# A change to a kernel

A Trainium2 kernel in raw Bass. Each change is traced through the code before it is run; then its result is given, and at the end why.

## The inputs

From the reference program:

~~~python
kernel_name = 'mk_sandwich_d1_jaxref_r4_3758f4'
_drawn_inputs = setup_inputs
def setup_inputs(seed: int=0):
    np.random.seed(seed)
    _w = jnp.asarray
    def _L0_attn_setup():
        import jax, jax.numpy as jnp
        import numpy as np
        H_HEADS = 16
        SEG = 64
        EPS = 1e-06
        key = jax.random.key(seed)
        ks = jax.random.split(key, 6)
        B, T, D = (2, 1024, 256)
        sc = 1.0 / np.sqrt(D)
        return {'x': jax.random.normal(ks[0], (B, T, D), jnp.float32), 'norm_w': jnp.ones((D,), jnp.float32), 'Wq': jax.random.normal(ks[1], (D, D), jnp.float32) * sc, 'Wk': jax.random.normal(ks[2], (D, D), jnp.float32) * sc, 'Wv': jax.random.normal(ks[3], (D, D), jnp.float32) * sc, 'Wo': jax.random.normal(ks[4], (D, D), jnp.float32) * sc, 'Wu': jax.random.normal(ks[5], (D, D), jnp.float32) * sc}
    _L0_attn_in = _L0_attn_setup()
    def _L0_ffn_setup():
        import jax, jax.numpy as jnp
        import numpy as np
        H = 256
        I = 256
        E = 16
        K = 4
        LIMIT = 7.0
        ALPHA = 1.702
        EPS = 1e-05
        key = jax.random.key(seed)
        ks = jax.random.split(key, 8)
        x = jax.random.normal(ks[0], (2, 128, H), dtype=jnp.float32)
        norm_scale = jnp.ones((H,), dtype=jnp.float32)
        wg = jax.random.normal(ks[1], (H, E), dtype=jnp.float32) * 0.02
        bg = jax.random.normal(ks[2], (E,), dtype=jnp.float32) * 0.02
        w1 = jax.random.normal(ks[3], (E, H, 2 * I), dtype=jnp.float32) * 0.02
        b1 = jax.random.normal(ks[4], (E, 2 * I), dtype=jnp.float32) * 0.02
        w2 = jax.random.normal(ks[5], (E, I, H), dtype=jnp.float32) * 0.02
        b2 = jax.random.normal(ks[6], (E, H), dtype=jnp.float32) * 0.02
        return {'x': x, 'norm_scale': norm_scale, 'wg': wg, 'bg': bg, 'w1': w1, 'b1': b1, 'w2': w2, 'b2': b2}
    _L0_ffn_in = _L0_ffn_setup()
    _d = {'L0_attn_x': _L0_attn_in['x'], 'L0_attn_norm_w': _L0_attn_in['norm_w'], 'L0_attn_Wq': _L0_attn_in['Wq'], 'L0_attn_Wk': _L0_attn_in['Wk'], 'L0_attn_Wv': _L0_attn_in['Wv'], 'L0_attn_Wo': _L0_attn_in['Wo'], 'L0_attn_Wu': _L0_attn_in['Wu'], 'L0_ffn_norm_scale': _L0_ffn_in['norm_scale'], 'L0_ffn_wg': _L0_ffn_in['wg'], 'L0_ffn_bg': _L0_ffn_in['bg'], 'L0_ffn_w1': _L0_ffn_in['w1'], 'L0_ffn_b1': _L0_ffn_in['b1'], 'L0_ffn_w2': _L0_ffn_in['w2'], 'L0_ffn_b2': _L0_ffn_in['b2']}
    _x0 = _d['L0_attn_x']
    _d['L0_attn_x'] = jax.random.normal(jax.random.fold_in(jax.random.key(seed), 1), (2, 2048, 256), dtype=_x0.dtype)
    del _x0
    return _d
def setup_inputs(seed=0):
    import zlib
    import numpy as np
    out = dict(_drawn_inputs(seed))
    spreads = {'L0_attn_norm_w': (1.0, 0.2), 'L0_ffn_norm_scale': (1.0, 0.6)}
    factors = {'L0_attn_Wu': 4.224,
     'L0_ffn_wg': 4.835,
     'L0_ffn_bg': 8.0,
     'L0_ffn_w1': 4.676,
     'L0_ffn_b1': 8.0,
     'L0_ffn_w2': 4.537,
     'L0_ffn_b2': 26.988}
    for name, (base, spread) in spreads.items():
        noise = np.random.default_rng([zlib.crc32(name.encode()), seed]).standard_normal(out[name].shape)
        drawn = base * np.exp(spread * noise) if base else spread * noise
        out[name] = jnp.asarray(drawn.astype(out[name].dtype))
    for name, factor in factors.items():
        out[name] = (out[name] * factor).astype(out[name].dtype)
    return out
~~~

## The kernel

This version passes the check below. Parts that the changes do not touch are left out, as marked.

~~~python
from contextlib import ExitStack
import numpy as np
import concourse.bass as bass
from concourse import mybir
P = 128
F32 = mybir.dt.float32
I32 = mybir.dt.int32
U32 = mybir.dt.uint32
BF16 = mybir.dt.bfloat16
ALU = mybir.AluOpType
ACT = mybir.ActivationFunctionType
AX_X = mybir.AxisListType.X
ds = bass.ds
B, T, D = 2, 2048, 256
H, DK, SEG = 16, 16, 64
NT = T // P
NTT = B * NT
NSEG = T // SEG
DC = D // P
G = 4
HV = DK + 1
HG = H // 2
SW = 2 * HG * HV
RING = 6
E, TOPK, INNER = 16, 4, 256
CAP = B * T + P
NBLK = B * T * TOPK // P + E
IDCOL = D + E
ROW = 276
QT4 = 4
NQ = NT // QT4
SEGT = 4
TURNS = [-(-(2 * i + 1) // SEGT) for i in range(NT)]
NTURN = sum(TURNS)
PER_BATCH = 325
CREDIT = 2
LN_EPS, ATT_RMS_EPS, DEN_EPS, FFN_RMS_EPS = 1e-5, 1e-6, 1e-6, 1e-5
LIMIT, ALPHA = 7.0, 1.702
C_IDENT = 0
C_CAUSAL = C_IDENT + P
C_MEANS = C_CAUSAL + SEG
C_SEGMEAN = C_MEANS + P
C_HEADS = C_SEGMEAN + 2
C_SCORE = C_HEADS + HG * HV
C_BEFORE = C_SCORE + NT * (NSEG + 1)
C_IOTA = C_BEFORE + P
C_BASE = C_IOTA + E
C_TOK = C_BASE + E
C_BLK = C_TOK + NTT
C_ALL = C_BLK + 2
def constants():
    c = np.zeros((P, C_ALL), np.float32)
    p = np.arange(P)
    c[:, C_IDENT:C_IDENT + P] = np.eye(P)
    c[:, C_CAUSAL:C_CAUSAL + SEG] = np.arange(SEG)[None] >= (p % SEG)[:, None]
    same = (p[:, None] // SEG) == (p[None] // SEG)
    c[:, C_MEANS:C_MEANS + P] = same * (p[:, None] <= p[None]) / ((p % SEG)[None] + 1.0)
    c[:, C_SEGMEAN:C_SEGMEAN + 2] = (p[:, None] // SEG == np.arange(2)[None]) / float(SEG)
    c[:, C_HEADS:C_HEADS + HG * HV] = (p[:, None] // DK) == (np.arange(HG * HV)[None] // HV)
    score = np.zeros((P, NT, NSEG + 1), np.float32)
    for i in range(NT):
        seg = 2 * i + p // SEG
        score[:, i, :NSEG] = np.where(seg[:, None] > np.arange(NSEG)[None], 0.0, -1e30)
    c[:, C_SCORE:C_BEFORE] = score.reshape(P, -1)
    c[:, C_BEFORE:C_BEFORE + P] = p[:, None] < p[None]
    c[:, C_IOTA:C_IOTA + E] = np.arange(E)
    c[:, C_BASE:C_BASE + E] = np.arange(E) * CAP
    c[:, C_TOK:C_TOK + NTT] = np.arange(NTT)[None] * P + p[:, None]
    c[:, C_BLK:C_BLK + 2] = (np.arange(2)[None] * P + p[:, None]) * P
    fill = np.zeros((P, ROW), np.int32)
    fill[:, IDCOL] = B * T + p
    return c, fill
def program(nc, x_in, norm_w, Wq, Wk, Wv, Wo, Wu, norm_scale, wg, bg, w1, b1, w2, b2,
            const_in, fill_in, out, lists, sums, parts_dram):
    with ExitStack() as ctx:
        def sb(name, shape, dt=F32):
            return ctx.enter_context(nc.sbuf_tensor(name, shape, dt))
        def sem(name):
            return ctx.enter_context(nc.semaphore(name))
        PS = ctx.enter_context(nc.psum_tensor("PS", [P, 8, 512], F32))
        const = sb("const", [P, C_ALL])
        fill = sb("fill", [P, ROW], I32)
        ident = const[:, C_IDENT:C_IDENT + P]
        X2 = sb("X2", [P, NTT, D])
        XO = sb("XO", [P, NT, D])
        arena = sb("arena", [P, 24576])
        PQT = arena[:, 0:4096].rearrange("p (i c t) -> p i c t", i=NT, c=2)
        SB = arena[:, 4096:4096 + NSEG * SW].rearrange("p (n c w) -> p n c w", n=NSEG, c=2)
        W1 = arena[:, 0:16384].rearrange("p (e c n) -> p e c n", e=E, c=DC)
        FS = arena[:, 0:NTT * D].rearrange("p (t d) -> p t d", t=NTT)
        W2 = arena[:, 16384:24576].rearrange("p (e c n) -> p e c n", e=E, c=DC)
        spare = [4096 + NSEG * SW]
        def early(shape):
            n = int(np.prod(shape))
            view = arena[:, spare[0]:spare[0] + n]
            spare[0] += n
            assert spare[0] <= 24576
            names = " ".join("abcd"[:len(shape)])
            return view.rearrange(f"p ({names}) -> p {names}", **dict(zip("abcd", shape)))
        SC = early([NT, NSEG + 1])
        WT = early([DC, 4 * D])
        WoT = early([DC, D])
        Wun = early([DC, D])
        wraw = arena[:, 0:2048].rearrange("p (k c d) -> p k c d", k=4, c=DC)
        nw = sb("nw", [P, DC])
        nsB = sb("nsB", [P, D])
        wgS = sb("wgS", [P, DC, E])
        bgB = sb("bgB", [P, E])
        zeros = early([SW])
        MV = sb("MV", [P, NTT, 2])
        RS = sb("RS", [P, NTT])
        RR = sb("RR", [P, NTT])
        tmpS = sb("tmpS", [P, NTT])
        sqS = sb("sqS", [P, NTT])
        XS = sb("XS", [P, 2, D])
        MT = early([DC, NSEG])
        VM = early([DC, NSEG])
        XT = sb("XT", [P, 2, DC, P])
        MC = sb("MC", [P, 2, D])
        EX = sb("EX", [P, 2, 2 * D])
        RL = sb("RL", [P, 2, 2 * D])
        PF = sb("PF", [P, 2, 2, H, 32])
        V1 = sb("V1", [P, 2, H, HV])
        QT = sb("QT", [P, 2, G, P])
        F2 = early([2, 2, D])
        Q2 = early([2, 2, P])
        KT = early([2, G, P])
        AM = early([2, G * G, SEG]).rearrange("p b (j g) c -> p b j g c", j=G)
        SX = early([4, 2, HG * HV])
        AN = sb("AN", [P, 2, D])
        rden = sb("rden", [P, 2, H])
        ANT = early([2, DC, P])
        SCS = early([2, NSEG + 1])
# ... lines 134 to 137 left out
        NM = sb("NM", [P, NTT])
        LG = sb("LG", [P, QT4, E])
        M8 = sb("M8", [P, QT4, 8])
        I8 = sb("I8", [P, QT4, 8], U32)
        TV = sb("TV", [P, QT4, TOPK])
        TI = sb("TI", [P, QT4, TOPK])
        HN = EX[:].rearrange("p b (k d) -> p (b k) d", d=D)
        XNT = QT[:].rearrange("p b g t -> p (b g t)").rearrange("p (i c t) -> p i c t", i=QT4, c=DC)
        RLf = RL[:].rearrange("p b w -> p (b w)")
        OH = RLf[:, 0:QT4 * TOPK * E].rearrange("p (i j e) -> p i j e", j=TOPK, e=E)
        OT = RLf[:, 256:256 + QT4 * TOPK * E].rearrange("p (i j e) -> p i j e", j=TOPK, e=E)
        ST = RLf[:, 512:512 + 6 * NTT].rearrange("p (t s) -> p t s", t=NTT)
        MK = sb("MK", [P, QT4, E])
# ... lines 151 to 153 left out
        PR = sb("PR", [P, QT4, E])
        CNT = sb("CNT", [P, E])
        POSF = sb("POSF", [P, QT4, TOPK])
        POS = sb("POS", [P, NT, TOPK], I32)
        TOKI = sb("TOKI", [P, NTT], I32)
        RW = sb("RW", [P, NT, ROW])
        XR = RW[:, 0:RING]
        ti32 = sb("ti32", [P, E], I32)
        nb = sb("nb", [P, E])
        cum = sb("cum", [P, E])
        onesE = sb("onesE", [P, E])
        cmp = sb("cmp", [P, 2, E])
        cmq = sb("cmq", [P, 2, E])
        blkE, blkC, blkR = sb("blkE", [P, 2]), sb("blkC", [P, 2]), sb("blkR", [P, 2])
        early_W1 = -(-(4096 + NSEG * SW + NT * (NSEG + 1)) // (DC * 2 * INNER))
        tabE = sb("tabE", [1, NBLK], I32)
        tabR = sb("tabR", [1, NBLK], I32)
        padF = sb("padF", [1, E])
        padR = sb("padR", [1, E], I32)
        b1s = arena[0:E, 6144:6144 + 2 * INNER]
        b2s = arena[0:E, 7168:7168 + D]
        bh = arena[0:E, 2048:2048 + 1152].bitcast(BF16).rearrange("e (k n) -> e k n", k=3)
        bres = arena[0:E, 4096:4096 + 1536].rearrange("e (k n) -> e k n", k=2)
        b1h = XO[0:3].rearrange("k i d -> k (i d)").bitcast(BF16).rearrange("k (e n) -> k e n", e=E)
        b2h = PF[0:3].rearrange("k a b h w -> k (a b h w)").bitcast(BF16).rearrange("k (e n) -> k e n", e=E)
        XRT = QT[:].rearrange("p b g t -> p b (g t)")[:, :, 0:D].rearrange("p b (c t) -> p b c t", c=DC)
        sT = QT[:].rearrange("p b g t -> p b (g t)")[:, :, D:2 * D].rearrange("p b (c t) -> p b c t", c=DC)
        hA, hS = EX[:, :, 0:INNER], EX[:, :, INNER:2 * INNER]
        hB, sS = RL[:, :, 0:INNER], RL[:, :, INNER:2 * INNER]
        YS = AN
# ... lines 184 to 197 left out
        S = {n: sem(n) for n in names}
        h_out = sem("h_stored")
        sc_out = sem("scattered")
        pad_out, table_ready = sem("fill_stored"), sem("table_ready")
        blocks_ready, blocks_T_ready = sem("blocks_ready"), sem("blocks_T_ready")
        w_in = [sem("expert_weights_even"), sem("expert_weights_odd")]
        biasq = sem("bias_parts")
        biasd = sem("bias_moved")
        xr_in = [sem(f"rows_loaded_{k}") for k in range(RING)]
        enames = ("xrT_ready", "xrT_copied", "hid_ready", "lin_ready", "sig_ready", "gate_lin_ready",
                  "s_ready", "sT_ready", "sT_copied", "y_ready", "y_scaled", "sum_added", "result_ready")
        S.update({n: sem(n) for n in enames})
        added = sem("block_added")
        f_in = [sem(f"sums_loaded_{k}") for k in range(4)]
# ... lines 212 to 217 left out
        def met(eng):
            eng.sem_inc(turns, 1)
        def done(eng, name, count):
            eng.wait_ge(S[name], count + CREDIT)
        def inc(ins, name):
            return ins.then_inc(S[name], 1)
# ... lines 224 to 234 left out
        def parts(s, inner):
            if inner:
                return True, True, True, True
            return s + 1 < NT, s < NT, 1 <= s <= NT, 2 <= s
        def store_fill(eng, first, last):
            with eng.Fori(first // 4, last // 4) as m:
                for k in range(4):
                    row = eng.value_load(padR[0:1, ds(4 * m + k, 1)], min_val=0, max_val=E * CAP - P)
                    eng.dma_start(lists[ds(row, P), :], fill[:].bitcast(F32)).then_inc(pad_out, 16)
        @block.sync
        def _(sp):
            sp.dma_start(const[:], const_in).then_inc(const_in_s, 16)
            for b in range(B):
                if b:
# ... lines 249 to 266 left out
            def store_normed(n):
                t = n * QT4
                done(sp, "h_ready", t + QT4)
                sp.dma_start(sums[ds(t * P, QT4 * P), :].rearrange("(t p) d -> p t d", p=P), HN).then_inc(h_out, 16)
            with sp.Fori(0, (B - 1) * NQ) as n:
                store_normed(n)
            def load_weights(n, dst, src):
                if n >= 2:
                    sp.wait_ge(w_in[n % 2], 16 * (n // 2))
                sp.dma_start(dst, src.rearrange("(c p) n -> p c n", p=P)).then_inc(w_in[n % 2], 16)
            done(sp, "gates_ready", B)
            done(sp, "xo_done", B * NT)
            done(sp, "states_stored", B * NT)
            done(sp, "q_stored", B * NT)
            for e in range(E):
                load_weights(e, W2[:, e], w2[e])
            for n, e in enumerate(range(early_W1, E)):
                load_weights(E + n, W1[:, e], w1[e])
            with sp.Fori((B - 1) * NQ, B * NQ - 1) as n:
                store_normed(n)
            done(sp, "combined", B)
            for e in range(early_W1):
                load_weights(2 * E - early_W1 + e, W1[:, e], w1[e])
            store_normed(B * NQ - 1)
            done(sp, "xnT_copied", B * NT // 2)
            sp.dma_start(b1h, parts_dram[:, :, 0:2 * INNER]).then_inc(biasd, 16)
            sp.dma_start(b2h, parts_dram[:, :, 2 * INNER:3 * INNER]).then_inc(biasd, 16)
            sp.wait_ge(table_ready, 1)
            sp.wait_ge(small_in, 64)
            sp.dma_start(lists[E * CAP:E * CAP + P, :], fill[:].bitcast(F32)).then_inc(pad_out, 16)
            store_fill(sp, 0, E // 2)
            sp.wait_ge(pad_out, 16 * (E + 2))
            sp.wait_ge(sc_out, 16 * TOPK * NTT)
            def load_rows(k, slot):
                row = sp.value_load(tabR[0:1, ds(k, 1)], min_val=0, max_val=E * CAP)
                sp.dma_start(XR[:, slot], lists[ds(row, P), :]).then_inc(xr_in[slot], 16)
            for k in range(RING):
                load_rows(k, k)
            with sp.Fori(1, NBLK // RING) as m:
                for slot in range(RING):
                    done(sp, "sum_added", RING * m + slot - RING + 1)
                    load_rows(RING * m + slot, slot)
            done(sp, "sum_added", NBLK)
            for k in range(4):
                sp.dma_start(FS[:, 8 * k:8 * k + 8, :], sums[8 * k * P:8 * (k + 1) * P, :].rearrange(
# ... lines 312 to 318 left out
        def _(pe):
# ... lines 320 to 430 left out
            def attended_T(b, s, p):
                done(pe, "attn_normed", b * NT + s + 1)
                for c in range(DC):
                    last = pe.transpose(PS[:, 3, c * P:(c + 1) * P], AN[:, p, c * P:(c + 1) * P], ident)
                inc(last, "attnT_ready")
            def out_proj(b, s, p):
                done(pe, "attnT_copied", b * NT + s + 1)
                for c in range(DC):
                    last = pe.matmul(PS[:, 4, 0:D], lhsT=ANT[:, p, c, :], rhs=WoT[:, c, :],
                                     start=(c == 0), stop=(c == DC - 1))
                inc(last, "wo_ready")
# ... lines 442 to 526 left out
            pe.wait_ge(blocks_ready, 1)
            for k, column in enumerate((blkR[:, 0:1], blkR[:, 1:2], blkE[:, 0:1], blkE[:, 1:2])):
                last = pe.transpose(PS[0:1, 0, k * P:(k + 1) * P], column, ident)
            last.then_inc(blocks_T_ready, 1)
            pe.wait_ge(biasd, 48)
            pe.wait_ge(table_ready, 1)
            def turn_rows(k, m, slot):
                par = slot % 2
                pe.wait_ge(xr_in[slot], 16 * m + 16)
                done(pe, "xrT_copied", k - 1)
                for c in range(DC):
                    last = pe.transpose(PS[:, par, c * P:(c + 1) * P], XR[:, slot, c * P:(c + 1) * P], ident)
                inc(last, "xrT_ready")
            def hidden(k, par):
                e = pe.value_load(tabE[0:1, ds(k, 1)], min_val=0, max_val=E - 1)
                done(pe, "xrT_copied", k + 1)
                done(pe, "gate_lin_ready", k - 1)
                done(pe, "lin_ready", k - 1)
                w = arena[:, ds(e * 1024, 1024)].rearrange("p (c f two) -> p c two f", c=DC, two=2)
                for c in range(DC):
                    pe.matmul(PS[:, 2 + par, :], lhsT=XRT[:, par, c, :], rhs=w[:, c], start=(c == 0), stop=False)
                bias = b1h.rearrange("k e n -> k (e n)")[:, ds(e * 512, 512)].rearrange("k (f two) -> k two f", two=2)
                inc(pe.matmul(PS[:, 2 + par, :], lhsT=onesB[0:3, :], rhs=bias, start=False, stop=True), "hid_ready")
            def turn_s(k, par):
                done(pe, "s_ready", k + 1)
                done(pe, "sT_copied", k - 1)
                for c in range(2):
                    last = pe.transpose(PS[:, 4 + par, c * P:(c + 1) * P], sS[:, par, c * P:(c + 1) * P], ident)
                inc(last, "sT_ready")
            def expert_out(k, par):
                e = pe.value_load(tabE[0:1, ds(k, 1)], min_val=0, max_val=E - 1)
                done(pe, "sT_copied", k + 1)
                done(pe, "y_scaled", k - 1)
                for c in range(2):
                    pe.matmul(PS[:, 6 + par, 0:D], lhsT=sT[:, par, c, :],
                              rhs=arena[:, ds(e * 512 + (16384 + c * D), D)], start=(c == 0), stop=False)
                inc(pe.matmul(PS[:, 6 + par, 0:D], lhsT=onesB[0:3, :],
                              rhs=b2h.rearrange("k e n -> k (e n)")[:, ds(e * D, D)], start=False, stop=True),
                    "y_ready")
            for par in range(2):
                pe.wait_ge(w_in[par], 16 * E)
            def block_step(k, m, j, inner=False):
                if inner or k + 1 < NBLK:
                    hidden(k + 1, (j + 1) % 2)
                turn_s(k, j % 2)
                if inner or k + 2 < NBLK:
                    turn_rows(k + 2, m + (j + 2) // RING, (j + 2) % RING)
                if inner or k >= 1:
                    expert_out(k - 1, (j + 1) % 2)
            turn_rows(0, 0, 0)
            turn_rows(1, 0, 1)
# ... lines 578 to 586 left out
        @block.scalar
        def _(act):
            for n in ("xT_copied", "mcur_copied", "exp_done", "relu_done", "v_copied", "kT_copied", "attnT_copied",
                      "gate_exp", "xnT_copied", "h_ready", "sum_normed", "q2_kept", "states_stored", "q_stored", "top_exp", "xrT_copied", "sig_ready", "y_scaled"):
                act.sem_inc(S[n], CREDIT)
            act.sem_inc(seeded, 1)
            act.wait_ge(seeded, 5)
            def root(asked, n):
                act.wait_ge(sqrt_asked, asked)
                nc.scalar.activation(sqS[:, 0:n], tmpS[:, 0:n], ACT.Sqrt).then_inc(sqrt_done, 1)
# ... lines 597 to 651 left out
                def scaled(i, dst, src):
                    return nc.scalar.activation(dst, src, ACT.Identity, scale=RS2[:, i:i + 1], bias=NM[:, i:i + 1])
# ... lines 654 to 681 left out
            def copy_rows(k, par):
                done(act, "xrT_ready", k + 1)
                done(act, "hid_ready", k - 1)
                inc(nc.scalar.copy(XRT[:, par], PS[:, par, 0:D].rearrange("p (c t) -> p c t", c=DC)), "xrT_copied")
            def sigmoid(k, par):
                done(act, "lin_ready", k + 1)
                done(act, "s_ready", k - 1)
                inc(nc.scalar.activation(hS[:, par], hA[:, par], ACT.Sigmoid, scale=ALPHA), "sig_ready")
            def scale_out(k, slot):
                par = slot % 2
                e = act.value_load(tabE[0:1, ds(k, 1)], min_val=0, max_val=E - 1)
                done(act, "y_ready", k + 1)
                done(act, "sum_added", k - 1)
                met(act)
                inc(nc.scalar.activation(YS[:, par], PS[:, 6 + par, 0:D], ACT.Copy,
                                         scale=XR[:, slot, ds(e + D, 1)]), "y_scaled")
            def block_step(k, j, inner=False):
                if inner or k + 1 < NBLK:
                    sigmoid(k + 1, (j + 1) % 2)
                if inner or k + 2 < NBLK:
                    copy_rows(k + 2, j % 2)
                if inner or k >= 1:
                    scale_out(k - 1, (j - 1) % RING)
            copy_rows(0, 0)
            copy_rows(1, 1)
            sigmoid(0, 0)
            for j in range(RING):
# ... lines 709 to 724 left out
        def _(v):
            order = [0]
            def own(ins):
                order[0] += 1
                ins.then_inc(dve, 1)
                v.wait_ge(dve, order[0])
            for n in ("raw_score_read", "xs0_ready", "mean_copied", "vm_copied", "xs_ready", "score_taken", "feat_ready", "qT_copied",
                      "state0_kept", "state1_kept", "masked", "attn_normed", "xo_done", "gate_arg", "gates_ready",
                      "z_used", "combined", "xn_ready", "sum_asked", "roots_ready", "logit_used", "top_arg", "mask_ready", "routed",
                      "lin_ready", "gate_lin_ready", "s_ready", "sT_copied", "result_ready", "score_stored"):
                v.sem_inc(S[n], CREDIT)
            v.sem_inc(h_out, 16)
            v.sem_inc(seeded, 1)
            v.memset(zeros[:], 0.0).then_inc(prep, 1)
            v.memset(PF[:], 0.0).then_inc(prep, 1)
            v.memset(V1[:], 1.0).then_inc(prep, 1)
# ... lines 741 to 768 left out
            def tile(x, i):
                return x[:, ds(i, 1), :].rearrange("p o d -> p (o d)")
# ... lines 771 to 796 left out
                def own_b(ins, wait=True):
                    local[0] += 1
                    ins.then_inc(ordB, 1)
                    if wait:
                        v.wait_ge(ordB, b * PER_BATCH + local[0])
                def root_b(dst, n, arg, k):
                    arg.then_inc(sqrt_asked, 1)
                    v.wait_ge(sqrt_done, 3 * NQ * b + 3 + k)
                    own_b(v.reciprocal(dst, sqS[:, 0:n]))
# ... lines 806 to 816 left out
                def enter(s, par):
                    done(v, "front_T_ready", b * NT + s - 1)
                    inc(v.tensor_copy(XS[:, par], tile(XO, s)), "xs_ready")
# ... lines 820 to 873 left out
                        inc(v.tensor_scalar(tile(SC, s), SCS[:, par], 1.0, None, ALU.mult), "score_stored")
# ... lines 875 to 891 left out
                def stat(i, src):
                    stats[0] += 1
                    met(v)
                    v.bn_stats(ST[:, i, :], src).then_inc(ord3, 1)
# ... lines 896 to 1019 left out
                v.sem_inc(S["combined"], 1)
# ... lines 1021 to 1024 left out
            own(v.tensor_scalar(ti32[:], CNT[:], float(P - 1), None, ALU.add))
            own(v.tensor_scalar(ti32[:], ti32[:], 7, None, ALU.arith_shift_right))
            own(v.tensor_copy(nb[:], ti32[:]))
            own(v.tensor_tensor_scan(cum[:], onesE[:], nb[:], 0.0, ALU.mult, ALU.add))
            own(v.tensor_scalar(cum[:], cum[:], float(P), None, ALU.mult))
            blk = const[:, C_BLK:C_BLK + 2]
            cumB = cum[:].unsqueeze(1).broadcast_to([P, 2, E])
            own(v.tensor_tensor(cmp[:], cumB, blk.unsqueeze(2).broadcast_to([P, 2, E]), ALU.is_le))
            own(v.tensor_reduce(blkE[:], cmp[:], AX_X, ALU.add))
            own(v.tensor_tensor(cmq[:], cmp[:], cumB, ALU.mult))
            own(v.tensor_reduce(blkC[:], cmq[:], AX_X, ALU.max))
            own(v.scalar_tensor_tensor(blkR[:], blkE[:], float(CAP), blkC[:], ALU.mult, ALU.subtract))
            own(v.tensor_tensor(blkR[:], blkR[:], blk, ALU.add))
            v.sem_inc(blocks_ready, 1)
            v.wait_ge(blocks_T_ready, 1)
            own(v.tensor_scalar(tabR[:], PS[0:1, 0, 0:NBLK], float(E * CAP), None, ALU.min))
            own(v.tensor_scalar(tabE[:], PS[0:1, 0, 2 * P:2 * P + NBLK], float(E - 1), None, ALU.min))
            own(v.tensor_tensor(padF[:], CNT[0:1, :], const[0:1, C_BASE:C_BASE + E], ALU.add))
            own(v.tensor_copy(padR[:], padF[:]))
            v.sem_inc(table_ready, 1)
            v.wait_ge(h_out, 16 * (B * NQ + 1))
            def clip(k, par):
                done(v, "hid_ready", k + 1)
                done(v, "s_ready", k - 1)
                inc(v.tensor_scalar(hA[:, par], PS[:, 2 + par, 0:INNER], LIMIT, None, ALU.min), "lin_ready")
                inc(v.tensor_scalar(hB[:, par], PS[:, 2 + par, INNER:2 * INNER], LIMIT, -LIMIT, ALU.min, ALU.max),
                    "gate_lin_ready")
            def activate(k, par):
                done(v, "sT_ready", k - 1)
                done(v, "gate_lin_ready", k + 1)
                v.scalar_tensor_tensor(hB[:, par], hB[:, par], 1.0, hA[:, par], ALU.add, ALU.mult).then_inc(ordE, 1)
                v.wait_ge(ordE, k + 1)
                done(v, "sig_ready", k + 1)
                inc(v.tensor_tensor(sS[:, par], hB[:, par], hS[:, par], ALU.mult), "s_ready")
            def copy_s(k, par):
                done(v, "sT_ready", k + 1)
                done(v, "y_ready", k - 1)
                inc(v.tensor_copy(sT[:, par], PS[:, 4 + par, 0:D].rearrange("p (c t) -> p c t", c=2)), "sT_copied")
            clip(0, 0)
            activate(0, 0)
            def block_step(k, par):
                clip(k + 1, 1 - par)
                copy_s(k, par)
                activate(k + 1, 1 - par)
            with v.Fori(0, NBLK // 2 - 1) as m:
                block_step(2 * m, 0)
                block_step(2 * m + 1, 1)
            block_step(NBLK - 2, 0)
            copy_s(NBLK - 1, 1)
            def add_x2(k):
                v.wait_ge(final_normed, 8 * (k + 1))
                for t in range(8 * k, 8 * k + 8):
                    inc(v.tensor_tensor(FS[:, t], FS[:, t], X2[:, t], ALU.add), "result_ready")
# ... lines 1078 to 1098 left out
        def _(pool):
            for n in ("rows_sent", "sum_added"):
                pool.sem_inc(S[n], CREDIT)
            pool.memset(RW[:], 0.0).then_inc(prep, 1)
            pool.sem_inc(seeded, 1)
            pool.wait_ge(seeded, 5)
            pool.wait_ge(prep, 9)
            with pool.Fori(0, B) as b:
                for i in range(NT):
                    if i % QT4 == 0:
                        done(pool, "routed", b * NQ + i // QT4 + 1)
                        met(pool)
                    for j in range(TOPK):
                        pool.indirect_dma_start(
                            out=lists, out_offset=bass.IndirectOffsetOnAxis(ap=POS[:, i, j:j + 1], axis=0),
                            in_=RW[:, i], in_offset=None).then_inc(sc_out, 16)
                pool.wait_ge(sc_out, 16 * TOPK * NT * (b + 1))
                pool.sem_inc(S["rows_sent"], 1)
            pool.wait_ge(h_out, 16 * (B * NQ + 1))
            pool.wait_ge(pad_out, 16 * (E + 2))
            with pool.Fori(0, NBLK // RING) as m:
                for slot in range(RING):
                    k = RING * m + slot
                    done(pool, "y_scaled", k + 1)
                    met(pool)
                    pool.indirect_dma_start(
                        out=sums,
                        out_offset=bass.IndirectOffsetOnAxis(ap=XR[:, slot, IDCOL:IDCOL + 1].bitcast(I32), axis=0),
                        in_=YS[:, slot % 2], in_offset=None, compute_op=ALU.add).then_inc(added, 16)
                    pool.wait_ge(added, 16 * k + 16)
                    pool.sem_inc(S["sum_added"], 1)
def kernel(**inputs):
# ... lines 1131 to 1135 left out
    arrays, args = {}, []
    c, fill = constants()
    for name, a in [(n, inputs[n]) for n in order] + [("consts", c), ("fill_rows", fill)]:
        a = np.ascontiguousarray(a)
        arrays[f"in_{name}"] = a
        args.append(nc.dram_tensor(f"in_{name}", a.shape, mybir.dt.from_np(a.dtype), kind="ExternalInput").ap())
    out = nc.dram_tensor("out", (B, T, D), F32, kind="ExternalOutput").ap()
    lists = nc.dram_tensor("lists", (E * CAP + P, ROW), F32, kind="Internal").ap()
    sums = nc.dram_tensor("sums", (B * T + P, D), F32, kind="Internal").ap()
    parts = nc.dram_tensor("bias_parts", (3, E, 3 * INNER), BF16, kind="Internal").ap()
    program(nc, *args, out, lists, sums, parts)
    return _run(nc, [arrays], core_ids=[0]).results[0]["out"]
~~~

## The check

Each version is built for the chip and then run in the instruction-level simulator with its race detector on. The run must end, and the outputs must be finite and agree with the reference within bounds. A version can fail by a data race, a semaphore race, a deadlock, NaN or inf, wrong values, a read of memory that it has not written, or a refusal by the build. The simulator fills memory that was never written with NaN and refuses most reads of bytes that still belong to an earlier tile.

## Change 1, to the kernel above

~~~diff
--- before.py
+++ after.py
@@ -6,6 +6,7 @@
 F32 = mybir.dt.float32
 I32 = mybir.dt.int32
 U32 = mybir.dt.uint32
+F32R = mybir.dt.float32r
 BF16 = mybir.dt.bfloat16
 ALU = mybir.AluOpType
 ACT = mybir.ActivationFunctionType
@@ -21,9 +22,13 @@
 HV = DK + 1
 HG = H // 2
 SW = 2 * HG * HV
-RING = 6
+RING = 8
 E, TOPK, INNER = 16, 4, 256
 CAP = B * T + P
+WRING = 3
+EW = 3 * 2 * 2 * INNER
+AREN = 15360
+PASS = WRING * EW + 8 * D
 NBLK = B * T * TOPK // P + E
 IDCOL = D + E
 ROW = 276
@@ -47,7 +52,8 @@
 C_BASE = C_IOTA + E
 C_TOK = C_BASE + E
 C_BLK = C_TOK + NTT
-C_ALL = C_BLK + 2
+C_SLOT = C_BLK + 2
+C_ALL = C_SLOT + E
 def constants():
     c = np.zeros((P, C_ALL), np.float32)
     p = np.arange(P)
@@ -67,11 +73,13 @@
     c[:, C_BASE:C_BASE + E] = np.arange(E) * CAP
     c[:, C_TOK:C_TOK + NTT] = np.arange(NTT)[None] * P + p[:, None]
     c[:, C_BLK:C_BLK + 2] = (np.arange(2)[None] * P + p[:, None]) * P
+    place = np.arange(E) % WRING * EW
+    c[:, C_SLOT:C_SLOT + E - 1] = np.diff(place)
     fill = np.zeros((P, ROW), np.int32)
     fill[:, IDCOL] = B * T + p
     return c, fill
 def program(nc, x_in, norm_w, Wq, Wk, Wv, Wo, Wu, norm_scale, wg, bg, w1, b1, w2, b2,
-            const_in, fill_in, out, lists, sums, parts_dram):
+            const_in, fill_in, out, lists, sums, parts_dram, split_dram):
     with ExitStack() as ctx:
         def sb(name, shape, dt=F32):
             return ctx.enter_context(nc.sbuf_tensor(name, shape, dt))
@@ -83,40 +91,44 @@
         ident = const[:, C_IDENT:C_IDENT + P]
         X2 = sb("X2", [P, NTT, D])
         XO = sb("XO", [P, NT, D])
-        arena = sb("arena", [P, 24576])
+        arena = sb("arena", [P, AREN])
+        with nc.sbuf_tensor("passes", [P, PASS], F32) as passes:
+            pass
+        products = sb("products", [P, PASS], F32R)
         PQT = arena[:, 0:4096].rearrange("p (i c t) -> p i c t", i=NT, c=2)
         SB = arena[:, 4096:4096 + NSEG * SW].rearrange("p (n c w) -> p n c w", n=NSEG, c=2)
-        W1 = arena[:, 0:16384].rearrange("p (e c n) -> p e c n", e=E, c=DC)
         FS = arena[:, 0:NTT * D].rearrange("p (t d) -> p t d", t=NTT)
-        W2 = arena[:, 16384:24576].rearrange("p (e c n) -> p e c n", e=E, c=DC)
-        spare = [4096 + NSEG * SW]
-        def early(shape):
+        spare = {"arena": 4096 + NSEG * SW, "passes": 0}
+        def early(shape, where="passes"):
             n = int(np.prod(shape))
-            view = arena[:, spare[0]:spare[0] + n]
-            spare[0] += n
-            assert spare[0] <= 24576
+            tensor, size = (arena, AREN) if where == "arena" else (passes, PASS)
+            view = tensor[:, spare[where]:spare[where] + n]
+            spare[where] += n
+            assert spare[where] <= size, where
             names = " ".join("abcd"[:len(shape)])
             return view.rearrange(f"p ({names}) -> p {names}", **dict(zip("abcd", shape)))
-        SC = early([NT, NSEG + 1])
+        SC = early([NT, NSEG + 1], "arena")
         WT = early([DC, 4 * D])
-        WoT = early([DC, D])
-        Wun = early([DC, D])
+        WoT = early([DC, D], "arena")
+        Wun = early([DC, D], "arena")
         wraw = arena[:, 0:2048].rearrange("p (k c d) -> p k c d", k=4, c=DC)
+        raw = early([2 * INNER], "arena")
+        halves = early([2, 2 * INNER])
         nw = sb("nw", [P, DC])
         nsB = sb("nsB", [P, D])
         wgS = sb("wgS", [P, DC, E])
         bgB = sb("bgB", [P, E])
-        zeros = early([SW])
+        zeros = early([SW], "arena")
         MV = sb("MV", [P, NTT, 2])
         RS = sb("RS", [P, NTT])
         RR = sb("RR", [P, NTT])
         tmpS = sb("tmpS", [P, NTT])
         sqS = sb("sqS", [P, NTT])
-        XS = sb("XS", [P, 2, D])
+        XS = early([2, D])
         MT = early([DC, NSEG])
         VM = early([DC, NSEG])
-        XT = sb("XT", [P, 2, DC, P])
-        MC = sb("MC", [P, 2, D])
+        XT = early([2, DC, P])
+        MC = early([2, D])
         EX = sb("EX", [P, 2, 2 * D])
         RL = sb("RL", [P, 2, 2 * D])
         PF = sb("PF", [P, 2, 2, H, 32])
@@ -165,9 +177,11 @@
         cmp = sb("cmp", [P, 2, E])
         cmq = sb("cmq", [P, 2, E])
         blkE, blkC, blkR = sb("blkE", [P, 2]), sb("blkC", [P, 2]), sb("blkR", [P, 2])
-        early_W1 = -(-(4096 + NSEG * SW + NT * (NSEG + 1)) // (DC * 2 * INNER))
         tabE = sb("tabE", [1, NBLK], I32)
         tabR = sb("tabR", [1, NBLK], I32)
+        tabW = arena[0:1, NTT * D:NTT * D + NBLK].bitcast(I32)
+        tabD = arena[0:1, NTT * D + NBLK:NTT * D + NBLK + E].bitcast(I32)
+        blkW = sb("blkW", [P, 2])
         padF = sb("padF", [1, E])
         padR = sb("padR", [1, E], I32)
         b1s = arena[0:E, 6144:6144 + 2 * INNER]
@@ -176,8 +190,11 @@
         bres = arena[0:E, 4096:4096 + 1536].rearrange("e (k n) -> e k n", k=2)
         b1h = XO[0:3].rearrange("k i d -> k (i d)").bitcast(BF16).rearrange("k (e n) -> k e n", e=E)
         b2h = PF[0:3].rearrange("k a b h w -> k (a b h w)").bitcast(BF16).rearrange("k (e n) -> k e n", e=E)
-        XRT = QT[:].rearrange("p b g t -> p b (g t)")[:, :, 0:D].rearrange("p b (c t) -> p b c t", c=DC)
-        sT = QT[:].rearrange("p b g t -> p b (g t)")[:, :, D:2 * D].rearrange("p b (c t) -> p b c t", c=DC)
+        def operand(k):
+            at = WRING * EW + k * 2 * D
+            return products[:, at:at + 2 * D]
+        XRT = products[:, WRING * EW:WRING * EW + 4 * D].rearrange("p (b h c t) -> p b h c t", b=2, h=2, c=DC)
+        sTh, sTl = (operand(k).rearrange("p (b c t) -> p b c t", b=2, c=DC) for k in (2, 3))
         hA, hS = EX[:, :, 0:INNER], EX[:, :, INNER:2 * INNER]
         hB, sS = RL[:, :, 0:INNER], RL[:, :, INNER:2 * INNER]
         YS = AN
@@ -200,12 +217,13 @@
         sc_out = sem("scattered")
         pad_out, table_ready = sem("fill_stored"), sem("table_ready")
         blocks_ready, blocks_T_ready = sem("blocks_ready"), sem("blocks_T_ready")
-        w_in = [sem("expert_weights_even"), sem("expert_weights_odd")]
+        w_in = sem("expert_weights")
+        raw_in, split_made, split_out = sem("raw_piece_loaded"), sem("piece_split"), sem("piece_stored")
         biasq = sem("bias_parts")
         biasd = sem("bias_moved")
         xr_in = [sem(f"rows_loaded_{k}") for k in range(RING)]
         enames = ("xrT_ready", "xrT_copied", "hid_ready", "lin_ready", "sig_ready", "gate_lin_ready",
-                  "s_ready", "sT_ready", "sT_copied", "y_ready", "y_scaled", "sum_added", "result_ready")
+                  "s_ready", "sT_ready", "sT_copied", "xrT_low", "sT_low", "y_ready", "y_scaled", "sum_added", "result_ready")
         S.update({n: sem(n) for n in enames})
         added = sem("block_added")
         f_in = [sem(f"sums_loaded_{k}") for k in range(4)]
@@ -241,6 +259,9 @@
                 for k in range(4):
                     row = eng.value_load(padR[0:1, ds(4 * m + k, 1)], min_val=0, max_val=E * CAP - P)
                     eng.dma_start(lists[ds(row, P), :], fill[:].bitcast(F32)).then_inc(pad_out, 16)
+        def load_rows(eng, k, slot):
+            row = eng.value_load(tabR[0:1, ds(k, 1)], min_val=0, max_val=E * CAP)
+            eng.dma_start(XR[:, slot], lists[ds(row, P), :]).then_inc(xr_in[slot], 16)
         @block.sync
         def _(sp):
             sp.dma_start(const[:], const_in).then_inc(const_in_s, 16)
@@ -270,23 +291,19 @@
                 sp.dma_start(sums[ds(t * P, QT4 * P), :].rearrange("(t p) d -> p t d", p=P), HN).then_inc(h_out, 16)
             with sp.Fori(0, (B - 1) * NQ) as n:
                 store_normed(n)
-            def load_weights(n, dst, src):
-                if n >= 2:
-                    sp.wait_ge(w_in[n % 2], 16 * (n // 2))
-                sp.dma_start(dst, src.rearrange("(c p) n -> p c n", p=P)).then_inc(w_in[n % 2], 16)
+            def load_weights(e):
+                at = e % WRING * EW
+                sp.wait_ge(w_in, 16 * e + 16)
+                sp.dma_start(products[:, at:at + EW].bitcast(F32), split_dram[e]).then_inc(w_in, 16)
             done(sp, "gates_ready", B)
             done(sp, "xo_done", B * NT)
             done(sp, "states_stored", B * NT)
             done(sp, "q_stored", B * NT)
-            for e in range(E):
-                load_weights(e, W2[:, e], w2[e])
-            for n, e in enumerate(range(early_W1, E)):
-                load_weights(E + n, W1[:, e], w1[e])
+            sp.wait_ge(split_out, 16 * 3 * E)
+            for e in range(WRING):
+                load_weights(e)
             with sp.Fori((B - 1) * NQ, B * NQ - 1) as n:
                 store_normed(n)
-            done(sp, "combined", B)
-            for e in range(early_W1):
-                load_weights(2 * E - early_W1 + e, W1[:, e], w1[e])
             store_normed(B * NQ - 1)
             done(sp, "xnT_copied", B * NT // 2)
             sp.dma_start(b1h, parts_dram[:, :, 0:2 * INNER]).then_inc(biasd, 16)
@@ -297,15 +314,12 @@
             store_fill(sp, 0, E // 2)
             sp.wait_ge(pad_out, 16 * (E + 2))
             sp.wait_ge(sc_out, 16 * TOPK * NTT)
-            def load_rows(k, slot):
-                row = sp.value_load(tabR[0:1, ds(k, 1)], min_val=0, max_val=E * CAP)
-                sp.dma_start(XR[:, slot], lists[ds(row, P), :]).then_inc(xr_in[slot], 16)
             for k in range(RING):
-                load_rows(k, k)
-            with sp.Fori(1, NBLK // RING) as m:
-                for slot in range(RING):
-                    done(sp, "sum_added", RING * m + slot - RING + 1)
-                    load_rows(RING * m + slot, slot)
+                load_rows(sp, k, k)
+            for e in range(WRING, E):
+                blocks = sp.value_load(tabD[0:1, e - WRING:e - WRING + 1], min_val=0, max_val=NBLK)
+                sp.wait_ge(S["y_ready"], blocks + CREDIT)
+                load_weights(e)
             done(sp, "sum_added", NBLK)
             for k in range(4):
                 sp.dma_start(FS[:, 8 * k:8 * k + 8, :], sums[8 * k * P:8 * (k + 1) * P, :].rearrange(
@@ -527,50 +541,56 @@
             pe.wait_ge(blocks_ready, 1)
             for k, column in enumerate((blkR[:, 0:1], blkR[:, 1:2], blkE[:, 0:1], blkE[:, 1:2])):
                 last = pe.transpose(PS[0:1, 0, k * P:(k + 1) * P], column, ident)
+            for k in range(2):
+                last = pe.transpose(PS[0:1, 1, k * P:(k + 1) * P], blkW[:, k:k + 1], ident)
             last.then_inc(blocks_T_ready, 1)
             pe.wait_ge(biasd, 48)
             pe.wait_ge(table_ready, 1)
             def turn_rows(k, m, slot):
                 par = slot % 2
                 pe.wait_ge(xr_in[slot], 16 * m + 16)
-                done(pe, "xrT_copied", k - 1)
+                done(pe, "xrT_low", k - 1)
                 for c in range(DC):
                     last = pe.transpose(PS[:, par, c * P:(c + 1) * P], XR[:, slot, c * P:(c + 1) * P], ident)
                 inc(last, "xrT_ready")
+            def product(out, xh, xl, w, at, step, n):
+                for c in range(DC):
+                    high, low = (products[:, ds(w + (at + c * step[0] + part * step[1]), n)] for part in range(2))
+                    for x, y in ((xh, high), (xh, low), (xl, high)):
+                        pe.matmul(out, lhsT=x(c), rhs=y, start=(c == 0 and x is xh and y is high), stop=False)
             def hidden(k, par):
                 e = pe.value_load(tabE[0:1, ds(k, 1)], min_val=0, max_val=E - 1)
-                done(pe, "xrT_copied", k + 1)
+                w = pe.value_load(tabW[0:1, ds(k, 1)], min_val=0, max_val=(WRING - 1) * EW)
+                done(pe, "xrT_low", k + 1)
                 done(pe, "gate_lin_ready", k - 1)
                 done(pe, "lin_ready", k - 1)
-                w = arena[:, ds(e * 1024, 1024)].rearrange("p (c f two) -> p c two f", c=DC, two=2)
-                for c in range(DC):
-                    pe.matmul(PS[:, 2 + par, :], lhsT=XRT[:, par, c, :], rhs=w[:, c], start=(c == 0), stop=False)
+                pe.wait_ge(w_in, e * 16 + 32)
+                product(PS[:, 2 + par, :], lambda c: XRT[:, par, 0, c, :], lambda c: XRT[:, par, 1, c, :],
+                        w, 0, (4 * INNER, 2 * INNER), 2 * INNER)
                 bias = b1h.rearrange("k e n -> k (e n)")[:, ds(e * 512, 512)].rearrange("k (f two) -> k two f", two=2)
                 inc(pe.matmul(PS[:, 2 + par, :], lhsT=onesB[0:3, :], rhs=bias, start=False, stop=True), "hid_ready")
             def turn_s(k, par):
                 done(pe, "s_ready", k + 1)
-                done(pe, "sT_copied", k - 1)
+                done(pe, "sT_low", k - 1)
                 for c in range(2):
                     last = pe.transpose(PS[:, 4 + par, c * P:(c + 1) * P], sS[:, par, c * P:(c + 1) * P], ident)
                 inc(last, "sT_ready")
             def expert_out(k, par):
                 e = pe.value_load(tabE[0:1, ds(k, 1)], min_val=0, max_val=E - 1)
-                done(pe, "sT_copied", k + 1)
+                w = pe.value_load(tabW[0:1, ds(k, 1)], min_val=0, max_val=(WRING - 1) * EW)
+                done(pe, "sT_low", k + 1)
                 done(pe, "y_scaled", k - 1)
-                for c in range(2):
-                    pe.matmul(PS[:, 6 + par, 0:D], lhsT=sT[:, par, c, :],
-                              rhs=arena[:, ds(e * 512 + (16384 + c * D), D)], start=(c == 0), stop=False)
+                product(PS[:, 6 + par, 0:D], lambda c: sTh[:, par, c, :], lambda c: sTl[:, par, c, :],
+                        w, 8 * INNER, (D, 2 * INNER), D)
                 inc(pe.matmul(PS[:, 6 + par, 0:D], lhsT=onesB[0:3, :],
                               rhs=b2h.rearrange("k e n -> k (e n)")[:, ds(e * D, D)], start=False, stop=True),
                     "y_ready")
-            for par in range(2):
-                pe.wait_ge(w_in[par], 16 * E)
             def block_step(k, m, j, inner=False):
                 if inner or k + 1 < NBLK:
                     hidden(k + 1, (j + 1) % 2)
-                turn_s(k, j % 2)
                 if inner or k + 2 < NBLK:
                     turn_rows(k + 2, m + (j + 2) // RING, (j + 2) % RING)
+                turn_s(k, j % 2)
                 if inner or k >= 1:
                     expert_out(k - 1, (j + 1) % 2)
             turn_rows(0, 0, 0)
@@ -587,7 +607,7 @@
         @block.scalar
         def _(act):
             for n in ("xT_copied", "mcur_copied", "exp_done", "relu_done", "v_copied", "kT_copied", "attnT_copied",
-                      "gate_exp", "xnT_copied", "h_ready", "sum_normed", "q2_kept", "states_stored", "q_stored", "top_exp", "xrT_copied", "sig_ready", "y_scaled"):
+                      "gate_exp", "xnT_copied", "h_ready", "sum_normed", "q2_kept", "states_stored", "q_stored", "top_exp", "xrT_copied", "sT_copied", "sig_ready", "y_scaled"):
                 act.sem_inc(S[n], CREDIT)
             act.sem_inc(seeded, 1)
             act.wait_ge(seeded, 5)
@@ -682,7 +702,11 @@
             def copy_rows(k, par):
                 done(act, "xrT_ready", k + 1)
                 done(act, "hid_ready", k - 1)
-                inc(nc.scalar.copy(XRT[:, par], PS[:, par, 0:D].rearrange("p (c t) -> p c t", c=DC)), "xrT_copied")
+                inc(nc.scalar.copy(XRT[:, par, 0], PS[:, par, 0:D].rearrange("p (c t) -> p c t", c=DC)), "xrT_copied")
+            def copy_s(k, par):
+                done(act, "sT_ready", k + 1)
+                done(act, "y_ready", k - 1)
+                inc(nc.scalar.copy(sTh[:, par], PS[:, 4 + par, 0:D].rearrange("p (c t) -> p c t", c=DC)), "sT_copied")
             def sigmoid(k, par):
                 done(act, "lin_ready", k + 1)
                 done(act, "s_ready", k - 1)
@@ -700,8 +724,12 @@
                     sigmoid(k + 1, (j + 1) % 2)
                 if inner or k + 2 < NBLK:
                     copy_rows(k + 2, j % 2)
+                copy_s(k, j % 2)
                 if inner or k >= 1:
                     scale_out(k - 1, (j - 1) % RING)
+                if inner or 3 <= k < NBLK + 3 - RING:
+                    done(act, "sum_added", k - 2)
+                    load_rows(act, k + (RING - 3), (j - 3) % RING)
             copy_rows(0, 0)
             copy_rows(1, 1)
             sigmoid(0, 0)
@@ -731,9 +759,10 @@
             for n in ("raw_score_read", "xs0_ready", "mean_copied", "vm_copied", "xs_ready", "score_taken", "feat_ready", "qT_copied",
                       "state0_kept", "state1_kept", "masked", "attn_normed", "xo_done", "gate_arg", "gates_ready",
                       "z_used", "combined", "xn_ready", "sum_asked", "roots_ready", "logit_used", "top_arg", "mask_ready", "routed",
-                      "lin_ready", "gate_lin_ready", "s_ready", "sT_copied", "result_ready", "score_stored"):
+                      "lin_ready", "gate_lin_ready", "s_ready", "sT_low", "xrT_low", "result_ready", "score_stored"):
                 v.sem_inc(S[n], CREDIT)
             v.sem_inc(h_out, 16)
+            v.sem_inc(w_in, 16)
             v.sem_inc(seeded, 1)
             v.memset(zeros[:], 0.0).then_inc(prep, 1)
             v.memset(PF[:], 0.0).then_inc(prep, 1)
@@ -1025,12 +1054,17 @@
             own(v.tensor_scalar(ti32[:], CNT[:], float(P - 1), None, ALU.add))
             own(v.tensor_scalar(ti32[:], ti32[:], 7, None, ALU.arith_shift_right))
             own(v.tensor_copy(nb[:], ti32[:]))
+            own(v.tensor_scalar(nb[:], nb[:], 1.0, None, ALU.max))
             own(v.tensor_tensor_scan(cum[:], onesE[:], nb[:], 0.0, ALU.mult, ALU.add))
+            own(v.tensor_copy(tabD[:], cum[0:1, :]))
             own(v.tensor_scalar(cum[:], cum[:], float(P), None, ALU.mult))
             blk = const[:, C_BLK:C_BLK + 2]
             cumB = cum[:].unsqueeze(1).broadcast_to([P, 2, E])
             own(v.tensor_tensor(cmp[:], cumB, blk.unsqueeze(2).broadcast_to([P, 2, E]), ALU.is_le))
             own(v.tensor_reduce(blkE[:], cmp[:], AX_X, ALU.add))
+            own(v.tensor_tensor(cmq[:], cmp[:], const[:, C_SLOT:C_SLOT + E].unsqueeze(1).broadcast_to([P, 2, E]),
+                                ALU.mult))
+            own(v.tensor_reduce(blkW[:], cmq[:], AX_X, ALU.add))
             own(v.tensor_tensor(cmq[:], cmp[:], cumB, ALU.mult))
             own(v.tensor_reduce(blkC[:], cmq[:], AX_X, ALU.max))
             own(v.scalar_tensor_tensor(blkR[:], blkE[:], float(CAP), blkC[:], ALU.mult, ALU.subtract))
@@ -1038,6 +1072,7 @@
             v.sem_inc(blocks_ready, 1)
             v.wait_ge(blocks_T_ready, 1)
             own(v.tensor_scalar(tabR[:], PS[0:1, 0, 0:NBLK], float(E * CAP), None, ALU.min))
+            own(v.tensor_scalar(tabW[:], PS[0:1, 1, 0:NBLK], 1.0, None, ALU.mult))
             own(v.tensor_scalar(tabE[:], PS[0:1, 0, 2 * P:2 * P + NBLK], float(E - 1), None, ALU.min))
             own(v.tensor_tensor(padF[:], CNT[0:1, :], const[0:1, C_BASE:C_BASE + E], ALU.add))
             own(v.tensor_copy(padR[:], padF[:]))
@@ -1056,21 +1091,32 @@
                 v.wait_ge(ordE, k + 1)
                 done(v, "sig_ready", k + 1)
                 inc(v.tensor_tensor(sS[:, par], hB[:, par], hS[:, par], ALU.mult), "s_ready")
-            def copy_s(k, par):
-                done(v, "sT_ready", k + 1)
+            def low_rows(k, par):
+                done(v, "xrT_copied", k + 1)
+                done(v, "hid_ready", k - 1)
+                inc(v.tensor_tensor(XRT[:, par, 1], PS[:, par, 0:D].rearrange("p (c t) -> p c t", c=DC),
+                                    XRT[:, par, 0].bitcast(F32), ALU.subtract), "xrT_low")
+            def low_s(k, par):
+                done(v, "sT_copied", k + 1)
                 done(v, "y_ready", k - 1)
-                inc(v.tensor_copy(sT[:, par], PS[:, 4 + par, 0:D].rearrange("p (c t) -> p c t", c=2)), "sT_copied")
+                inc(v.tensor_tensor(sTl[:, par], PS[:, 4 + par, 0:D].rearrange("p (c t) -> p c t", c=DC),
+                                    sTh[:, par].bitcast(F32), ALU.subtract), "sT_low")
+            low_rows(0, 0)
+            low_rows(1, 1)
             clip(0, 0)
             activate(0, 0)
             def block_step(k, par):
                 clip(k + 1, 1 - par)
-                copy_s(k, par)
+                low_rows(k + 2, par)
+                low_s(k, par)
                 activate(k + 1, 1 - par)
             with v.Fori(0, NBLK // 2 - 1) as m:
                 block_step(2 * m, 0)
                 block_step(2 * m + 1, 1)
-            block_step(NBLK - 2, 0)
-            copy_s(NBLK - 1, 1)
+            clip(NBLK - 1, 1)
+            low_s(NBLK - 2, 0)
+            activate(NBLK - 1, 1)
+            low_s(NBLK - 1, 1)
             def add_x2(k):
                 v.wait_ge(final_normed, 8 * (k + 1))
                 for t in range(8 * k, 8 * k + 8):
@@ -1103,6 +1149,30 @@
             pool.sem_inc(seeded, 1)
             pool.wait_ge(seeded, 5)
             pool.wait_ge(prep, 9)
+            with pool.Fori(0, E) as e:
+                for j in range(3):
+                    n = 3 * e + j
+                    if j < DC:
+                        src = w1[ds(e, 1), j * P:(j + 1) * P, :].rearrange("o p n -> p (o n)")
+                    else:
+                        src = w2[ds(e, 1)].rearrange("o (c p) n -> p (o c) n", p=P)
+                    dst = raw if j < DC else raw.rearrange("p (c n) -> p c n", c=DC)
+                    pool.dma_start(dst, src).then_inc(raw_in, 16)
+                    pool.wait_ge(raw_in, 16 * n + 16)
+                    high, low = (halves[:, h].bitcast(F32R) for h in range(2))
+                    piece = raw
+                    if j < DC:
+                        high, low = (x.rearrange("p (two f) -> p two f", two=2) for x in (high, low))
+                        piece = raw.rearrange("p (f two) -> p two f", two=2)
+                    met(pool)
+                    pool.tensor_copy(high, piece).then_inc(split_made, 1)
+                    pool.wait_ge(split_made, 2 * n + 1)
+                    met(pool)
+                    pool.tensor_tensor(low, piece, high.bitcast(F32), ALU.subtract).then_inc(split_made, 1)
+                    pool.wait_ge(split_made, 2 * n + 2)
+                    pool.dma_start(split_dram[ds(e, 1), :, j * 4 * INNER:(j + 1) * 4 * INNER].rearrange(
+                        "o p n -> p (o n)"), halves[:].rearrange("p h n -> p (h n)")).then_inc(split_out, 16)
+                    pool.wait_ge(split_out, 16 * n + 16)
             with pool.Fori(0, B) as b:
                 for i in range(NT):
                     if i % QT4 == 0:
@@ -1142,6 +1212,7 @@
     out = nc.dram_tensor("out", (B, T, D), F32, kind="ExternalOutput").ap()
     lists = nc.dram_tensor("lists", (E * CAP + P, ROW), F32, kind="Internal").ap()
     sums = nc.dram_tensor("sums", (B * T + P, D), F32, kind="Internal").ap()
+    split = nc.dram_tensor("split_weights", (E, P, EW), F32, kind="Internal").ap()
     parts = nc.dram_tensor("bias_parts", (3, E, 3 * INNER), BF16, kind="Internal").ap()
-    program(nc, *args, out, lists, sums, parts)
+    program(nc, *args, out, lists, sums, parts, split)
     return _run(nc, [arrays], core_ids=[0]).results[0]["out"]
~~~

### Trace

1. Hunks in order.
 - Constants: `RING` 8, `WRING` 3, `EW` 3072, `AREN` 15360, `PASS` 11264, new column block `C_SLOT`.
 - SBUF: arena shrinks; `passes` is opened and closed, then `products` (F32R) is allocated; early buffers are divided between arena and `passes`; XS, XT and MC become early; `raw` and `halves` are new.
 - `tabW` and `tabD` lie in arena row 0; `blkW` is new; XRT, sTh and sTl move into `products`.
 - Semaphores: one `w_in`; new `raw_in`, `split_made`, `split_out`, `xrT_low`, `sT_low`.
 - SP: a three-slot weight ring, and only eight row loads. ACT issues later row loads and gains `copy_s`.
 - PE: two more table transposes (bank 1), three-term products, a reordered `block_step`.
 - DVE: `nb` at least 1, `tabD`/`blkW`/`tabW`, `low_rows`, `low_s`. Pool: weight splitting into DRAM `split_weights`.

2. Early space. Arena: 4096 + 32·272 = 12800; SC 528 gives 13328; WoT 13840; Wun 14352; raw 14864; zeros 15136, under 15360. Passes: WT 2048, halves 3072, XS 3584, MT and VM 3712, XT 4224, MC 4736, F2 5760, Q2 6272, KT 7296, AM 9344, SX 10432, ANT 10944, SCS 11010, under 11264. Lines 134 to 137 are left out.

3. Total SBUF. The printed tensors add to about 52410 words: const 1196, fill 276, X2 8192, XO 4096, arena 15360, products 11264, EX and RL 2048, PF 2048, V1 544, QT 1024, AN 512, RW 4416, the rest small. That is 209640 bytes; the Trainium skill's SBUF page gives about 208 KiB usable, 212992. About 3.3 KB remain for the undisplayed declarations and padding. Net growth is 2048 + 16 + 2 − 1536 = 530 words. The total cannot be closed exactly, so a small build risk stays.

4. Aliasing. `passes` closes before `products` of equal size opens, so both are evidently meant to share an address; how the allocator places them is not printed. Do weight loads overwrite live early data? `load_weights` fills words 0:9216 after `done(sp, "xo_done", B * NT)`, gates, states and queries, plus `sp.wait_ge(split_out, 16 * 3 * E)`. The old W1/W2 loads crossed WT, MT, VM, F2, KT, AM and SX behind those first waits. XS, XT and MC are newly exposed; they feed the per-tile pass, whose last result is `xo_done`, though some readers are left out. `halves` is covered by `split_out` at 768.
 SC, PQT and SB stay in the arena, which no weight load touches now, so dropping `done(sp, "combined", B)` uncovers nothing printed.

5. Operand area 9216:11264 held the AM tail, SX, ANT and SCS. Its first writer is ACT `copy_rows(0, 0)`, behind `xrT_ready`, behind PE's `table_ready`, which DVE raises after all routing. Ordered.

6. Pool split. Per piece n: DMA to raw, wait 16n+16; high, wait 2n+1; low, wait 2n+2; store, wait `split_out` 16n+16. For n=0: 16, 1, 2, 16; for n=47: 768, 95, 96, 768. The next raw write and the next halves write follow those waits, and the GpSimd waits meet the Pool warning about cores. W1 pieces sit at j·1024 with low at +512, de-interleaved; `product` uses steps (1024, 512). W2 sits at 2048 = 8·INNER with c step 256 and low step 512. Both match. DMA endpoints are F32 on both sides, so no cast goes to HWDGE.

7. Products. `start` holds only for c=0 with `xh` and `high`, so six matmuls and the bias form one group per bank (2+par, 512 columns; 6+par, 256). The farthest read: 6144 + 2048 + 256 + 512 + 256 = 9216, within the weight area. XRT low is PSUM minus the rounded high, so the dropped term is low·low only; values should hold.

8. Tables. `cmq` with C_SLOT sums diffs: expert 1 gives 3072, 2 gives 6144, 3 gives 0. Blocks past the end have all 15 diffs, giving place[15] = 0 with `tabE` 15, consistent. Is 144 blocks enough after `ALU.max`? Each expert takes at most c/128 + 1, so at most 128 + 16 = 144. An empty expert reads fill rows from its base, since `padR` is base + 0.
 `tabD` is copied before the multiply by P, so it holds cumulative blocks. `tabW` and `tabD` lie at 8192:8352, SB's bytes, written by DVE after `combined`; FS ends at 8192.

9. Bank 1 transposes come after `blocks_ready`, which rests on every routed count, hence every logit evacuation. DVE reads both tables before `table_ready`; PE waits on it before `turn_rows(1)`. No collision found.

10. `w_in`. DVE seeds 16. Load e waits 16e+16; after it the value is 16e+32, which `hidden` awaits. Load 0: 16, then 32; load 15: 256, then 272. Loads are one at a time, so no mixed increments. Reuse: load e waits `y_ready` at tabD[e−3] + 2, so all blocks of the old expert have finished both products.
 Can PE and SP wait on each other? hidden(t), t = tabD[e−1], is preceded by expert_out(t−3). SP needs expert_out(tabD[e−3]−1). Two experts of at least one block make tabD[e−3] ≤ t−2, so t−3 suffices, with equality at one block each. The `max` with 1 closes it.

11. Row ring. ACT at k=3 loads block 8 into slot 0 after `sum_added` ≥ 1+2, block 0 finished; at a middle k=70 it loads 75 into slot 3, freed by block 67; the last is k=138, block 143, slot 7. Block k−3 was scaled in step k−2 on ACT itself, so no self-wait. The tables and lists are ordered through SP's loads, PE and ACT. 144/8 = 18 whole trips; the peeled lines are left out.

12. Block loop order. PE: hidden(k+1), turn_rows(k+2), turn_s(k), expert_out(k−1). ACT: sigmoid(k+1), copy_rows(k+2), copy_s(k), scale_out(k−1). DVE: clip(k+1), low_rows(k+2), low_s(k), activate(k+1). Each wait looks to an earlier entry in the same step or an earlier step: turn_s(k) needs activate(k), step k−1; copy_s(k) needs expert_out(k−2), step k−1. The PE reorder is needed since DVE's low_rows precedes low_s, and it matches.
 DVE loop ends at k=141 with low_rows(143); the tail does clip 143, low_s 142, activate 143, low_s 143. Credits: `sT_copied` moved to ACT's list; `xrT_low` and `sT_low` are in DVE's.

13. Bank sharing. ACT reads bank par, then DVE after `xrT_copied`; PE rewrites after `xrT_low` k−1. Banks 4+par likewise with `sT_low`. XRT halves wait `hid_ready` k−1; sT halves wait `y_ready` k−1. All close.

14. Weighing: no fault is found in printed lines. The riskiest access is the weight-slot overwrite, closed by `sp.wait_ge(S["y_ready"], blocks + CREDIT)`. Residual risks are the space margin, the shared address of `passes` and unseen XS/XT/MC readers. The forecast is a pass.

Verdict before the run: it passes the check (chance of passing: 77 in 100).

### Result

The version passed the check.

## Why change 1 passed

A near version was refused by the build:

~~~text
ValueError: only gpsimd can initiate dmas that cast (dtypes that differ, or float32r to float32r), but attempted to cast in_=AP(tensor=DRamTensorHandle(name='split_weights', shape=VecI64([16, 128, 3072]), dtype=dt.float32r, base_partition=0, manual_sbuf_range=None, manual_base_name=None, donated_from=None), offset=0, ap=[[3072, 128], [1, 3072]], const_val=None, runtime_checks=(), dep_tracking_offset=None) to out=AP(tensor=SBTensorHandle(name='arena', shape=VecI64([128, 24576]), dtype=dt.float32r, base_partition=0, manual_sbuf_range=None, manual_base_name=None, donated_from=None), offset=15360, ap=[[24576, 128], [1, 3072]], const_val=None, runtime_checks=(), dep_tracking_offset=None)
[cut]
~~~

From that version to this one (the hunks that bear on the fault; 8 others are left out):

~~~diff
--- before.py
+++ after.py
@@ -91,28 +92,32 @@
         X2 = sb("X2", [P, NTT, D])
         XO = sb("XO", [P, NT, D])
-        arena = sb("arena", [P, 24576])
+        arena = sb("arena", [P, AREN])
+        with nc.sbuf_tensor("passes", [P, PASS], F32) as passes:
+            pass
+        products = sb("products", [P, PASS], F32R)
         PQT = arena[:, 0:4096].rearrange("p (i c t) -> p i c t", i=NT, c=2)
         SB = arena[:, 4096:4096 + NSEG * SW].rearrange("p (n c w) -> p n c w", n=NSEG, c=2)
         FS = arena[:, 0:NTT * D].rearrange("p (t d) -> p t d", t=NTT)
-        spare = [4096 + NSEG * SW]
-        def early(shape):
+        spare = {"arena": 4096 + NSEG * SW, "passes": 0}
+        def early(shape, where="passes"):
             n = int(np.prod(shape))
-            view = arena[:, spare[0]:spare[0] + n]
-            spare[0] += n
-            assert spare[0] <= 24576
+            tensor, size = (arena, AREN) if where == "arena" else (passes, PASS)
+            view = tensor[:, spare[where]:spare[where] + n]
+            spare[where] += n
+            assert spare[where] <= size, where
             names = " ".join("abcd"[:len(shape)])
             return view.rearrange(f"p ({names}) -> p {names}", **dict(zip("abcd", shape)))
-        SC = early([NT, NSEG + 1])
+        SC = early([NT, NSEG + 1], "arena")
         WT = early([DC, 4 * D])
-        WoT = early([DC, D])
-        Wun = early([DC, D])
+        WoT = early([DC, D], "arena")
+        Wun = early([DC, D], "arena")
         wraw = arena[:, 0:2048].rearrange("p (k c d) -> p k c d", k=4, c=DC)
-        raw = early([2 * INNER])
-        halves = sb("halves", [P, 2, 2 * INNER])
+        raw = early([2 * INNER], "arena")
+        halves = early([2, 2 * INNER])
         nw = sb("nw", [P, DC])
         nsB = sb("nsB", [P, D])
         wgS = sb("wgS", [P, DC, E])
         bgB = sb("bgB", [P, E])
-        zeros = early([SW])
+        zeros = early([SW], "arena")
         MV = sb("MV", [P, NTT, 2])
         RS = sb("RS", [P, NTT])
@@ -290,7 +293,7 @@
                 store_normed(n)
             def load_weights(e):
-                at = WBASE + e % WRING * EW
+                at = e % WRING * EW
                 sp.wait_ge(w_in, 16 * e + 16)
-                sp.dma_start(arenaR[:, at:at + EW], split_dram[e]).then_inc(w_in, 16)
+                sp.dma_start(products[:, at:at + EW].bitcast(F32), split_dram[e]).then_inc(w_in, 16)
             done(sp, "gates_ready", B)
             done(sp, "xo_done", B * NT)
@@ -1169,5 +1172,5 @@
                     pool.wait_ge(split_made, 2 * n + 2)
                     pool.dma_start(split_dram[ds(e, 1), :, j * 4 * INNER:(j + 1) * 4 * INNER].rearrange(
-                        "o p n -> p (o n)"), halves[:].rearrange("p h n -> p (h n)").bitcast(F32R)).then_inc(split_out, 16)
+                        "o p n -> p (o n)"), halves[:].rearrange("p h n -> p (h n)")).then_inc(split_out, 16)
                     pool.wait_ge(split_out, 16 * n + 16)
             with pool.Fori(0, B) as b:
@@ -1210,5 +1213,5 @@
     lists = nc.dram_tensor("lists", (E * CAP + P, ROW), F32, kind="Internal").ap()
     sums = nc.dram_tensor("sums", (B * T + P, D), F32, kind="Internal").ap()
-    split = nc.dram_tensor("split_weights", (E, P, EW), mybir.dt.float32r, kind="Internal").ap()
+    split = nc.dram_tensor("split_weights", (E, P, EW), F32, kind="Internal").ap()
     parts = nc.dram_tensor("bias_parts", (3, E, 3 * INNER), BF16, kind="Internal").ap()
     program(nc, *args, out, lists, sums, parts, split)
~~~

The easiest place to break was the weight load. `products` is declared `F32R`, yet it is filled by `sp.dma_start`, and SP issues HWDGE. The deciding rule is in the message: "only gpsimd can initiate dmas that cast (dtypes that differ, or float32r to float32r)". The Trainium skill's DMA page agrees: a float32r source is read as float32, so a float32r destination always casts, and casting needs SWDGE.

The near version declared `split_weights` as `mybir.dt.float32r` and loaded `arenaR[:, at:at + EW]`. The message names those two ends, with offset 15360, which is the old `WBASE` (24576 − 9216), so load 0 was refused. Here `products[:, at:at + EW].bitcast(F32)` receives an F32 `split_dram[e]`, so both ends are F32 and no cast is asked. The Pool store changed to plain F32 as well; the message does not name it.

After the load, slot reuse is held by `sp.wait_ge(S["y_ready"], blocks + CREDIT)`. `v.tensor_scalar(nb[:], nb[:], 1.0, None, ALU.max)` keeps that wait satisfiable: with at least one block per expert, PE has already issued the awaited `expert_out` when it stops at `w_in`. The near version was refused by the build, so it exercised none of this, and no version of the weight ring without those lines is shown. The simulator pass does not settle how a chip behaves.

The trace in hindsight. Step 6 closed the real risk with "DMA endpoints are F32 on both sides, so no cast goes to HWDGE"; step 10 closed the weight ring. Recounted: 15136 and 11010 words of early space, 209640 bytes, 768 for `split_out`, 272 for `w_in`, 9216 as the farthest read, 144 blocks, last load at k=138. One clause of step 12 is false: the PE reorder is not needed for the waits to close, since `turn_s(k)` waits on `s_ready` from step k−1 and `sT_low` from step k−2, so it would close before `turn_rows(k + 2)` as well. The verdict does not rest on that clause. The result settles the doubts of steps 3 and 4 for the build and simulator: the space fits, and nothing was flagged over the address of `passes` or over XS, XT and MC. Step 4 leaned on left-out readers of those three, step 9 on left-out logit evacuations, and step 11 on peeled lines left out.

To carry over. When an operand becomes float32r, check the dtype at both ends of each DMA that touches it: on SP or ACT a float32r destination counts as a cast even from a float32r source, whereas F32 views of both ends are a plain copy.
